# A change to a kernel

A Trainium2 kernel in raw Bass. Each change is traced through the code before it is run; then its result is given, and at the end why.

## The inputs

From the reference program:

~~~python
kernel_name = 'mk_hybrid_d1_jaxref_r4_7e269e'
~~~

The reference program's inputs, by name, type and shape:

~~~text
L0_attn_a_x: float32 [2, 2048, 256]
L0_attn_a_W_attn: float32 [256, 768]
L0_attn_a_W_proj: float32 [256, 256]
L0_attn_b_Wq: float32 [256, 256]
L0_attn_b_bq: float32 [256]
L0_attn_b_Wk: float32 [256, 256]
L0_attn_b_bk: float32 [256]
L0_attn_b_Wv: float32 [256, 256]
L0_attn_b_bv: float32 [256]
L0_attn_b_Wo: float32 [256, 256]
L0_attn_b_bo: float32 [256]
L0_attn_b_gamma: float32 [256]
L0_attn_b_beta: float32 [256]
L0_ffn_w1: float32 [1024, 256]
L0_ffn_b1: float32 [1024]
L0_ffn_w2: float32 [256, 1024]
L0_ffn_b2: float32 [256]
~~~

## The kernel

This version passes the check below. Parts that the changes do not touch are left out, as marked.

~~~python
from contextlib import ExitStack
import numpy as np
import concourse.bass as bass
from concourse import mybir
ALU = mybir.AluOpType
ACT = mybir.ActivationFunctionType
AX = mybir.AxisListType
F32 = mybir.dt.float32
F32R = mybir.dt.float32r
BF16 = mybir.dt.bfloat16
P = 128
B, T, D = 2, 2048, 256
H, HD = 16, 16
FF = 1024
KT = D // P
HT = FF // P
CH = 512
NC = T // CH
TB = CH // P
GH = 4
NG = H // GH
GROUPS = B * NG
STRIP = P // GH
SUMS = H * CH // P
BLOCKS = T // P
SCALE = HD ** -0.5
EPS = 1e-5
MASK = -1e37
PAIRS = 4
MROW = PAIRS * HD
ECHOIC, DECAY_LENGTH = 16, 512
SPAN = DECAY_LENGTH - 1
BAND = SPAN // P + 1
DECAY_COLS = (BAND + 1) * P
LEAD = 0.5
MBANKS, EBANKS = 3, 3
# ... lines 37 to 43 left out
def row_of(vector):
    return vector.rearrange("(a n) -> a n", a=1)
def columns_of(vector):
    return vector.rearrange("(t p) -> p t", p=P)
def phase_semaphores(nc, ctx, name):
    taken = []
    def give_back():
        nc.clear_and_free_semaphores(taken)
        nc.all_engine_barrier()
    def take(n):
        taken.append(nc.alloc_semaphore(name=f"{name}_{n}"))
        return taken[-1]
    ctx.callback(give_back)
    return take
def setup(nc, io, keep):
    with ExitStack() as ctx:
        sb = lambda n, s, d: ctx.enter_context(nc.sbuf_tensor(n, s, d))
# ... lines 61 to 65 left out
        turned = ctx.enter_context(nc.psum_tensor("w_turned", [P, 4, CH], F32))
# ... lines 67 to 72 left out
        block = ctx.enter_context(nc.Block())
        @block.sync
        def _(sp):
            sp.dma_start(w1[:, :, :], io["w1"].rearrange("(t p) d -> p t d", p=P)).then_inc(w_loaded, 16)
            sp.dma_start(w2[:, :, :], io["w2"].rearrange("(t p) d -> p t d", p=P)).then_inc(w_loaded, 16)
            with nc.allow_non_contiguous_dma(reason="biases as columns, once"):
                sp.dma_start(keep["b1"][:, :], columns_of(io["b1"])).then_inc(const_loaded, 16)
                sp.dma_start(keep["b2"][:, :], columns_of(io["b2"])).then_inc(const_loaded, 16)
            sp.dma_start(keep["decay"][:, :], io["decay"]).then_inc(const_loaded, 16)
            sp.wait_ge(const_loaded, 48)
        @block.gpsimd
        def _(pool):
            pool.memset(ident[:, :], 0.0).then_inc(zeroed, 1)
            pool.memset(identr[:, :].bitcast(F32), 0.0).then_inc(zeroed, 1)
            pool.memset(keep["mask_q"][:, :].bitcast(F32), 0.0).then_inc(zeroed, 1)
            pool.memset(keep["mask_k"][:, :].bitcast(F32), 0.0).then_inc(zeroed, 1)
            pool.memset(keep["ones_strip"][:, 0:HD], 0.0).then_inc(zeroed, 1)
            pool.memset(keep["ones_strip"][:, HD:STRIP], 1.0).then_inc(zeroed, 1)
            pool.wait_ge(zeroed, 6)
            for m in (ident, identr):
                pool.affine_select(out=m[:, :], in_=m[:, :].bitcast(F32), compare_op=ALU.not_equal, fill=1.0, base=0,
                                   pattern=[[-1, P]], channel_multiplier=1).then_inc(ident_ready, 1)
            pool.affine_select(out=keep["mask_q"][:, :], in_=keep["mask_q"][:, :].bitcast(F32), compare_op=ALU.is_ge,
                               fill=MASK, base=0, pattern=[[-1, P]], channel_multiplier=1).then_inc(ident_ready, 1)
            pool.affine_select(out=keep["mask_k"][:, :], in_=keep["mask_k"][:, :].bitcast(F32), compare_op=ALU.is_ge,
                               fill=MASK, base=0, pattern=[[1, P]], channel_multiplier=-1).then_inc(ident_ready, 1)
        @block.vector
        def _(dve):
            dve.wait_ge(w_loaded, 32)
            for w, s, n, tiles, alpha in ((w1, sign1, D, HT, keep["alpha1"]), (w2, sign2, FF, KT, keep["alpha2"])):
                step = 4 * (w is w2)
                below = neg[:, :, :].rearrange("p a b -> p (a b)").rearrange("p (t d) -> p t d", t=tiles)
                dve.tensor_reduce(alpha[:, :], w[:, :, :], AX.X, ALU.add,
                                  apply_absolute_value=True).then_inc(sign_step, 1)
                dve.wait_ge(sign_step, step + 1)
                dve.tensor_scalar(alpha[:, :], alpha[:, :], 1.0 / n, None, ALU.mult).then_inc(sign_step, 1)
                dve.wait_ge(sign_step, step + 2)
                dve.tensor_scalar(below, w[:, :, :], 0.0, None, ALU.is_lt).then_inc(sign_step, 1)
                dve.wait_ge(sign_step, step + 3)
                dve.scalar_tensor_tensor(out=s[:, :, :], in0=w[:, :, :], scalar=0.0, in1=below,
                                         op0=ALU.is_gt, op1=ALU.subtract).then_inc(sign_step, 1)
                dve.wait_ge(sign_step, step + 4)
            dve.sem_inc(signs_ready, 1)
            for n in range(8):
                dve.wait_ge(w_turned, n + 1)
                if n < 4:
                    kt, half = n // 2, n % 2
                    dst = keep["w1s"][:, kt, half * CH:(half + 1) * CH]
                    dve.tensor_copy(dst, turned[:, n % 4, :]).then_inc(w_kept, 1)
                else:
                    ht = 2 * (n - 4)
                    dst = keep["w2s"][:, ht:ht + 2, :]
                    dve.tensor_copy(dst, turned[:, n % 4, :].rearrange("p (a d) -> p a d", a=2)).then_inc(w_kept, 1)
        @block.tensor
        def _(pe):
            pe.wait_ge(ident_ready, 1)
            pe.wait_ge(signs_ready, 1)
            for n in range(8):
                if n >= 4:
                    pe.wait_ge(w_kept, n - 3)
                for q in range(4):
                    if n < 4:
                        kt, half = n // 2, n % 2
                        src = sign1[:, 4 * half + q, kt * P:(kt + 1) * P]
                    else:
                        ht = 2 * (n - 4) + q // 2
                        src = sign2[:, q % 2, ht * P:(ht + 1) * P]
                    mm = pe.transpose(turned[:, n % 4, q * P:(q + 1) * P], src, ident[:, :])
                mm.then_inc(w_turned, 1)
# ... lines 142 to 149 left out
def halves_variance(dve, var, half):
    return dve.scalar_tensor_tensor(out=var, in0=half[:, 0, :], scalar=0.25, in1=half[:, 1, :],
                                    op0=ALU.mult, op1=ALU.add)
def projections(nc, name, x_dram, weights, biases, v_ones, keep, dram):
    with ExitStack() as ctx:
        sb = lambda n, s, d: ctx.enter_context(nc.sbuf_tensor(f"{name}_{n}", s, d))
        ps = lambda n, s: ctx.enter_context(nc.psum_tensor(f"{name}_{n}", s, F32))
        sm = phase_semaphores(nc, ctx, name)
        wqkv = sb("wqkv", [P, KT, 3 * D], F32)
        bqk = sb("bqk", [P, 2 * KT], F32)
# ... lines 160 to 179 left out
        block = ctx.enter_context(nc.Block())
        M = 2 * KT
        STORE = 16 * (8 + NG)
        N_W = 16 * (len(weights) + 3 * bool(biases))
        @block.sync
        def _(sp):
            for src, (a, z) in weights:
                sp.dma_start(wqkv[:, :, a:z], src.rearrange("(t p) n -> p t n", p=P)).then_inc(w_in, 16)
            if biases:
                with nc.allow_non_contiguous_dma(reason="biases as columns, once"):
                    sp.dma_start(bqk[:, 0:KT], columns_of(biases[0])).then_inc(w_in, 16)
                    sp.dma_start(bqk[:, KT:M], columns_of(biases[1])).then_inc(w_in, 16)
                sp.dma_start(bv[:, :], row_of(biases[2]).to_broadcast([P, D])).then_inc(w_in, 16)
            for par in range(2):
                sp.sem_inc(stored[par], STORE)
            def store(b, c):
                G, par = NC * b + c, c % 2
                sp.wait_ge(hi_ready, M * G + M)
                sp.wait_ge(lo_ready, M * G + 2 * M)
                for hl, t in ((0, qk_hi), (1, qk_lo)):
                    for a in range(2):
                        for qk in range(2):
                            dst = dram["qk"][b, :, hl, qk, :, c * CH:(c + 1) * CH]
                            dst = dst.rearrange("(m a) p t -> a p m t", a=2)[a]
                            sp.dma_start(dst, t[64 * a:64 * a + 64, par, KT * qk:KT * qk + KT, :].bitcast(F32))\
                              .then_inc(stored[par], 16)
                sp.wait_ge(v_kept, G + 2)
                for gh in range(NG):
                    sp.dma_start(dram["v"][b, gh, c].rearrange("p (t j e) -> p t j e", t=TB, j=GH),
                                 vt[:, par, :, GH * gh:GH * gh + GH, :]).then_inc(stored[par], 16)
            with sp.Fori(0, B) as b:
                for c in range(NC):
                    sp.wait_ge(xn_ready, NC * b + c + 1)
                    sp.dma_start(x[:, c % 2, :, :], x_dram[b, c]).then_inc(x_in[c % 2], 16)
                    if c >= 1:
                        store(b, c - 1)
                store(b, NC - 1)
            for par in range(2):
                sp.wait_ge(stored[par], STORE * (B * NC // 2 + 1))
        @block.gpsimd
        def _(pool):
            for par in range(2):
                pool.memset(vt[:, par, :, :, HD:STRIP], 1.0 if v_ones else 0.0).then_inc(vt_filled, 1)
        @block.vector
        def _(dve):
            dve.sem_inc(xn_ready, 2)
            dve.sem_inc(lo_ready, M)
            dve.sem_inc(v_kept, 1)
            dve.wait_ge(w_in, N_W)
            dve.wait_ge(vt_filled, 2)
            def normalise(b, c):
                G, par = NC * b + c, c % 2
                dve.wait_ge(x_in[par], 16 * (2 * b + c // 2 + 1))
                for t in range(TB):
                    s = dve.bn_stats(stats[:, par, t, :], x[:, par, t, :])
                s.then_inc(chain, 1)
                dve.wait_ge(chain, 4 * G + 1)
                halves_sums(dve, stats[:, par, :, :], mean[:, par, :], half).then_inc(chain, 1)
                dve.wait_ge(chain, 4 * G + 2)
                halves_terms(dve, mean[:, par, :], half).then_inc(chain, 1)
                dve.wait_ge(chain, 4 * G + 3)
                halves_variance(dve, var[:, par, :], half).then_inc(var_ready, 1)
                dve.wait_ge(sd_ready, G + 1)
                dve.reciprocal(rs[:, par, :], sd[:, par, :]).then_inc(chain, 1)
                dve.wait_ge(chain, 4 * G + 4)
                dve.wait_ge(turned, G + 1)
                for t in range(TB):
                    s = dve.tensor_scalar(xn[:, par, t, :], x[:, par, t, :], mean[:, par, t:t + 1],
                                          rs[:, par, t:t + 1], ALU.subtract, ALU.mult)
                s.then_inc(xn_ready, 1)
            def finish(b, c):
                G, par = NC * b + c, c % 2
                dve.wait_ge(stored[par], STORE * (2 * b + c // 2 + 1))
                for m in range(M):
                    dve.wait_ge(hi_ready, M * G + m + 1)
                    dve.scalar_tensor_tensor(out=qk_lo[:, par, m, :], in0=pqk[:, m, :],
                                             scalar=bqk[:, m:m + 1] if biases else 0.0,
                                             in1=qk_hi[:, par, m, :].bitcast(F32), op0=ALU.add,
                                             op1=ALU.subtract).then_inc(lo_ready, 1)
                dve.wait_ge(v_done, G + 3)
                for t in range(TB):
                    src = pv[:, t, :].rearrange("p (h e) -> p h e", e=HD)
                    if biases:
                        s = dve.tensor_tensor(vt[:, par, t, :, 0:HD], src,
                                              bv[:, :].rearrange("p (h e) -> p h e", e=HD), ALU.add)
                    else:
                        s = dve.tensor_copy(vt[:, par, t, :, 0:HD], src)
                s.then_inc(v_kept, 1)
            with dve.Fori(0, B) as b:
                normalise(b, 0)
                for c in range(NC):
                    if c + 1 < NC:
                        normalise(b, c + 1)
                    finish(b, c)
        @block.scalar
        def _(act):
            act.sem_inc(xt_ready, 1)
            act.wait_ge(w_in, N_W)
            def root(b, c):
                G, par = NC * b + c, c % 2
                act.wait_ge(var_ready, G + 1)
                act.activation(sd[:, par, :], var[:, par, :], ACT.Sqrt).then_inc(sd_ready, 1)
            with act.Fori(0, B) as b:
                root(b, 0)
                for c in range(NC):
                    G, par = NC * b + c, c % 2
                    act.wait_ge(turned, G + 3)
                    act.wait_ge(v_done, G + 1)
                    act.activation(xt[:, par, :, :], pt[:, :, :], ACT.Copy).then_inc(xt_ready, 1)
                    if c + 1 < NC:
                        root(b, c + 1)
                    act.wait_ge(stored[par], STORE * (2 * b + c // 2 + 1))
                    for m in range(M):
                        act.wait_ge(qk_done, M * G + m + 1)
                        if biases:
                            act.activation(qk_hi[:, par, m, :], pqk[:, m, :], ACT.Identity,
                                           bias=bqk[:, m:m + 1]).then_inc(hi_ready, 1)
                        else:
                            act.activation(qk_hi[:, par, m, :], pqk[:, m, :], ACT.Copy).then_inc(hi_ready, 1)
        @block.tensor
        def _(pe):
            pe.sem_inc(turned, 2)
            pe.sem_inc(v_done, 2)
            pe.wait_ge(w_in, N_W)
            def turn(b, c):
                G, par = NC * b + c, c % 2
                pe.wait_ge(xn_ready, G + 3)
                pe.wait_ge(xt_ready, G + 1)
                for t in range(TB):
                    for kt in range(KT):
                        mm = pe.transpose(pt[:, kt, t * P:(t + 1) * P], xn[:, par, t, kt * P:(kt + 1) * P],
                                          keep["ident"][:, :])
                mm.then_inc(turned, 1)
            with pe.Fori(0, B) as b:
                turn(b, 0)
                for c in range(NC):
                    G, par = NC * b + c, c % 2
                    pe.wait_ge(xt_ready, G + 2)
                    for m in range(M):
                        pe.wait_ge(lo_ready, M * G + m + 1)
                        for kt in range(KT):
                            mm = pe.matmul(pqk[:, m, :], wqkv[:, kt, m * P:(m + 1) * P], xt[:, par, kt, :],
                                           start=(kt == 0), stop=(kt == KT - 1))
                        mm.then_inc(qk_done, 1)
                        if m == 1 and c + 1 < NC:
                            turn(b, c + 1)
                    pe.wait_ge(v_kept, G + 1)
                    for t in range(TB):
                        for kt in range(KT):
                            mm = pe.matmul(pv[:, t, :], xt[:, par, kt, t * P:(t + 1) * P],
                                           wqkv[:, kt, 2 * D:3 * D], start=(kt == 0), stop=(kt == KT - 1))
                    mm.then_inc(v_done, 1)
E_UNITS = GH * sum(TB * (c + 1) for c in range(NC))
M_UNITS = E_UNITS
KBS = E_UNITS // GH
BAND_UNITS = GH * sum(min(TB * (c + 1), TB + BAND) for c in range(NC))
def attention_plan(weights, rest, ahead):
    e, m = [], []
    for c in range(NC):
        last = TB * (c + 1) - 1
        for kb in range(last + 1):
            e += [(60.0 + CH - P * max(0, kb - TB * c), ("S", c, kb, j)) for j in range(GH)]
            if kb >= 1:
                e.append((0.0, ("PV", c, kb - 1)))
        e += [(0.0, ("PV", c, last)), (0.0, ("O", c))]
    n = 0
    for c in range(NC):
        units = []
        for qb in range(TB):
            for j in range(GH):
                for piece in range(c + 1):
                    units.append((60.0 + (CH if piece < c else P * (qb + 1)), ("M", n, c, qb, j, piece)))
                    n += 1
        m += units + [(0.0, ("MF", c)), (400.0, ("MT", c)), (400.0, ("MC", c))]
    m = spaced(m)
    total_e, total_m = sum(x for x, _ in e), sum(x for x, _ in m)
    timed, at = [], 0.0
    for cost, item in e if weights else ():
        at += cost
        timed.append((at / total_e, 0, len(timed), item))
    at = 0.0
    for cost, item in m:
        at += cost
        t = at / total_m - LEAD
        if t < 0 and ahead:
            timed.append((1 + t, 2, len(timed), (item[0], 1, *item[1:])))
        if t >= 0 and rest:
            timed.append((t, 1, len(timed), (item[0], 0, *item[1:])))
    return [item for _, _, _, item in sorted(timed)]
def spaced(m):
    out, late = [], []
    for cost, item in m:
        if item[0] in ("MT", "MC"):
            late.append([3 if item[0] == "MT" else 6, item])
            continue
        out.append((cost, item))
        for x in late:
# ... lines 377 to 382 left out
def attention(nc, name, decayed, keep, dram):
    with ExitStack() as ctx:
        sb = lambda n, s, d: ctx.enter_context(nc.sbuf_tensor(f"{name}_{n}", s, d))
        ps = lambda n, s: ctx.enter_context(nc.psum_tensor(f"{name}_{n}", s, F32))
        sm = phase_semaphores(nc, ctx, name)
        kop = sb("kop", [P, 2, GH, T], F32R)
        qop = sb("qop", [P, 2, GH, T], F32R)
        va = sb("va", [P, 2, BLOCKS, GH, STRIP], F32)
        wt = sb("wt", [P, 2, GH, CH], F32)
        wd = sb("wd", [P, 2, GH, CH], F32) if decayed else None
        mpart = sb("mpart", [P, NC, GH * TB, NC], F32)
        mneg = sb("mneg", [P, NC, GH * TB], F32)
        mrow = sb("mrow", [GH * TB, NC, P], F32R)
        y = sb("y", [P, 2, CH], F32)
        pm, pe_, po, px = ps("pm", [P, MBANKS, CH]), ps("ps", [P, EBANKS, CH]), ps("po", [P, CH]), ps("px", [P, CH])
        qk_in = [[sm(f"qk_in{i}{c}") for c in range(NC)] for i in range(2)]
        m_in = [sm(f"m_in{c}") for c in range(NC)]
        v_in, padded, rows_ready = [sm("v_in0"), sm("v_in1")], [sm("padded0"), sm("padded1")], sm("rows_ready")
        m_scores, m_reduced, m_final = sm("m_scores"), sm("m_reduced"), sm("m_final")
        x_written, x_read, mrow_ready = sm("x_written"), sm("x_read"), sm("mrow_ready")
        e_scores, e_weights, w_decayed = sm("e_scores"), sm("e_weights"), sm("w_decayed")
        pv_done, o_kept = sm("pv_done"), sm("o_kept")
        y_out = [sm(f"y_out{i}") for i in range(2)]
        block = ctx.enter_context(nc.Block())
        qk_g = dram["qk"].rearrange("b g h q (j d) t -> (b g) h q d j t", d=HD)
        v_g = dram["v"].rearrange("b g c p e -> (b g) p c e")
        y_g = dram["y"].rearrange("b g c p t -> (b g) c p t")
        QK_LOADS = 16 * (2 * PAIRS + 1)
        M_DMAS = 16 * GH
        STEP = attention_plan(True, True, True)
        FIRST = attention_plan(False, False, True)
        LAST = attention_plan(True, True, False)
        AHEAD = sum(item[0] == "MT" for item in FIRST)
        def steps(eng, step):
            step(-1, -1, 1, FIRST)
            with eng.Fori(0, GROUPS // 2 - 1) as i:
                for u in range(2):
                    step(2 * i + u, i, u, STEP)
            step(GROUPS - 2, GROUPS // 2 - 1, 0, STEP)
            step(GROUPS - 1, GROUPS // 2 - 1, 1, LAST)
        def maxima(g, i, par, d):
            return (par, i) if d == 0 else (1 - par, i + par)
        @block.sync
        def _(sp):
            for i in range(2):
                sp.sem_inc(y_out[i], 16)
            for c in range(NC):
                sp.sem_inc(m_in[c], M_DMAS)
            def load(g, par):
                for c in range(NC):
                    cols = slice(c * CH, (c + 1) * CH)
                    for r in range(PAIRS):
                        rows = slice(r * HD, (r + 1) * HD)
                        sp.dma_start(kop[rows, par, :, cols].bitcast(F32), qk_g[g, r % 2, 1, :, :, cols]).then_inc(qk_in[par][c], 16)
                        sp.dma_start(qop[rows, par, :, cols].bitcast(F32), qk_g[g, r // 2, 0, :, :, cols]).then_inc(qk_in[par][c], 16)
                    sp.dma_start(qop[MROW:MROW + 1, par, :, cols].bitcast(F32), kop[96:97, par, :, cols].bitcast(F32)).then_inc(qk_in[par][c], 16)
                sp.dma_start(va[:, par, :, :, :].rearrange("p (c t) j e -> p c (t j e)", c=NC), v_g[g])\
                  .then_inc(v_in[par], 16)
            def step(g, i, par, plan):
                for item in plan:
                    if item[0] == "MC":
                        _, d, c = item
                        mpar, _ = maxima(g, i, par, d)
                        sp.wait_ge(x_read, NC * (g + d) + c + 2)
                        for j in range(GH):
                            sp.dma_start(qop[MROW:MROW + 1, mpar, j, c * CH:(c + 1) * CH].bitcast(F32),
                                         mrow[TB * j:TB * j + TB, c, :].bitcast(F32)).then_inc(m_in[c], 16)
                    if item[0] == "O":
                        c = item[1]
                        sp.wait_ge(o_kept, NC * g + c + 2)
                        sp.dma_start(y_g[g, c], y[:, c % 2, :]).then_inc(y_out[c % 2], 16)
                if plan is STEP and not (isinstance(g, int) and g == GROUPS - 2):
                    sp.wait_ge(e_scores, E_UNITS * (g + 1))
                    sp.wait_ge(pv_done, KBS * (g + 1) + 2)
                    load(g + 2, par)
            sp.wait_ge(padded[0], 2)
            load(0, 0)
            sp.wait_ge(padded[1], 2)
            load(1, 1)
            steps(sp, step)
            for i in range(2):
                sp.wait_ge(y_out[i], 16 * (GROUPS * NC // 2 + 1))
        @block.gpsimd
        def _(pool):
            for par in range(2):
                pool.memset(kop[64:P, par, :, :].bitcast(F32), 0.0).then_inc(rows_ready, 1)
                pool.wait_ge(rows_ready, par + 1)
                pool.memset(kop[MROW:MROW + 1, par, :, :].bitcast(F32), 1.0).then_inc(padded[par], 1)
            if decayed:
                def step(g, i, par, plan):
                    seen = done = 0
                    for item in plan:
                        if item[0] != "S":
                            continue
                        _, c, kb, j = item
                        seen += 1
                        if TB * c - kb > BAND:
                            continue
                        kq = (seen - 1) // GH
                        a, z, u = band_columns(c, kb)
                        pool.wait_ge(e_weights, E_UNITS * g + seen + EBANKS)
                        pool.wait_ge(pv_done, KBS * g + kq + 1)
                        pool.tensor_tensor(wd[:, kq % 2, j, a:z], wt[:, kq % 2, j, a:z],
                                           keep["decay"][:, u:u + z - a], ALU.mult).then_inc(w_decayed, 1)
                        done += 1
                steps(pool, step)
        @block.scalar
        def _(act):
            act.sem_inc(e_weights, EBANKS)
            act.sem_inc(o_kept, 1)
            def step(g, i, par, plan):
                seen = 0
                for item in plan:
                    if item[0] == "S":
                        _, c, kb, j = item
                        a = P * max(0, kb - TB * c)
                        kq = seen // GH
                        act.wait_ge(e_scores, E_UNITS * g + seen + 1)
                        act.wait_ge(pv_done, KBS * g + kq + 1)
                        act.activation(wt[:, kq % 2, j, a:CH], pe_[:, seen % EBANKS, 0:CH - a], ACT.Exp,
                                       scale=SCALE).then_inc(e_weights, 1)
                        seen += 1
                    if item[0] == "O":
                        c = item[1]
                        act.wait_ge(pv_done, KBS * g + seen // GH + 2)
                        act.wait_ge(y_out[c % 2], 16 * (2 * g + c // 2 + 1))
                        act.activation(y[:, c % 2, :], po[:, :], ACT.Copy).then_inc(o_kept, 1)
            steps(act, step)
        @block.vector
        def _(dve):
            for par in range(2):
                dve.memset(qop[64:P, par, :, :].bitcast(F32), 0.0).then_inc(padded[par], 1)
            dve.sem_inc(m_reduced, MBANKS)
            dve.sem_inc(x_read, 1)
            def step(g, i, par, plan):
                for item in plan:
                    if item[0] == "M":
                        _, d, n, c, qb, j, piece = item
                        w = CH if piece < c else P * (qb + 1)
                        dve.wait_ge(m_scores, M_UNITS * (g + d) + n + 1)
                        dve.tensor_reduce(mpart[:, c, TB * j + qb, piece:piece + 1], pm[:, n % MBANKS, 0:w],
                                          AX.X, ALU.max).then_inc(m_reduced, 1)
                    if item[0] == "MF":
                        _, d, c = item
                        dve.wait_ge(m_reduced, M_UNITS * (g + d) + GH * sum(TB * (a + 1) for a in range(c + 1)) + MBANKS)
                        dve.tensor_reduce(mneg[:, c, :], mpart[:, c, :, 0:c + 1], AX.X, ALU.max,
                                          negate=True).then_inc(m_final, 1)
                    if item[0] == "MC":
                        _, d, c = item
                        dve.wait_ge(x_written, NC * (g + d) + c + 1)
                        dve.wait_ge(m_in[c], M_DMAS * (g + d + 1))
                        dve.tensor_copy(mrow[:, c, :], px[0:GH * TB, 0:P]).then_inc(x_read, 1)
            steps(dve, step)
        @block.tensor
        def _(pe):
            pe.sem_inc(pv_done, 2)
            for par in range(2):
                pe.wait_ge(padded[par], 2)
            def step(g, i, par, plan):
                e = kq = band = 0
                for item in plan:
                    if item[0] == "M":
                        _, d, n, c, qb, j, piece = item
                        mpar, before = maxima(g, i, par, d)
                        if (qb, j, piece) == (0, 0, 0):
                            pe.wait_ge(qk_in[mpar][c], QK_LOADS * (before + 1))
                        w = CH if piece < c else P * (qb + 1)
                        bank = n % MBANKS
                        pe.wait_ge(m_reduced, M_UNITS * (g + d) + max(n + 1, MBANKS))
                        q0 = c * CH + qb * P
                        mm = pe.matmul(pm[:, bank, 0:w], qop[:, mpar, j, q0:q0 + P],
                                       kop[:, mpar, j, piece * CH:piece * CH + w], start=True, stop=piece < c)
                        if piece == c:
                            mm = pe.matmul(pm[:, bank, w - P:w], keep["identr"][:, :], keep["mask_q"][:, :],
                                           start=False, stop=True)
                        mm.then_inc(m_scores, 1)
                    if item[0] == "MT":
                        _, d, c = item
                        pe.wait_ge(m_final, NC * (g + d) + c + 1)
                        pe.wait_ge(x_read, NC * (g + d) + c + 1)
                        pe.matmul(px[0:GH * TB, 0:P], mneg[:, c, :], keep["ident"][:, :], start=True, stop=True)\
                          .then_inc(x_written, 1)
                    if item[0] == "S":
                        _, c, kb, j = item
                        if kb == 0 and j == 0:
                            pe.wait_ge(m_in[c], M_DMAS * (g + 2))
                            if c == 0:
                                pe.wait_ge(v_in[par], 16 * (i + 1))
                        a = P * max(0, kb - TB * c)
                        bank = e % EBANKS
                        pe.wait_ge(e_weights, E_UNITS * g + max(e + 1, EBANKS))
                        diagonal = kb >= TB * c
                        mm = pe.matmul(pe_[:, bank, 0:CH - a], kop[:, par, j, kb * P:(kb + 1) * P],
                                       qop[:, par, j, c * CH + a:(c + 1) * CH], start=True, stop=not diagonal)
                        if diagonal:
                            mm = pe.matmul(pe_[:, bank, 0:P], keep["identr"][:, :], keep["mask_k"][:, :],
                                           start=False, stop=True)
                        mm.then_inc(e_scores, 1)
                        e += 1
                    if item[0] == "PV":
                        _, c, kb = item
                        a = P * max(0, kb - TB * c)
                        last = kb == TB * (c + 1) - 1
                        in_band = TB * c - kb <= BAND
                        pe.wait_ge(e_weights, E_UNITS * g + GH * (kq + 1) + EBANKS)
                        if kb == 0:
                            pe.wait_ge(o_kept, NC * g + c + 1)
                        if decayed:
                            for j in range(GH):
                                mm = pe.matmul(po[STRIP * j:STRIP * (j + 1), a:CH], keep["ones_strip"][:, :],
                                               wt[:, kq % 2, j, a:CH], start=(kb == 0), stop=False)
                            if in_band:
                                band += GH
                                pe.wait_ge(w_decayed, BAND_UNITS * g + band)
                                a, z, _ = band_columns(c, kb)
                                for j in range(GH):
                                    mm = pe.matmul(po[STRIP * j:STRIP * (j + 1), a:z], va[:, par, kb, j, :],
                                                   wd[:, kq % 2, j, a:z], start=False, stop=last)
                        else:
                            for j in range(GH):
                                mm = pe.matmul(po[STRIP * j:STRIP * (j + 1), a:CH], va[:, par, kb, j, :],
                                               wt[:, kq % 2, j, a:CH], start=(kb == 0), stop=last)
                        mm.then_inc(pv_done, 1)
                        kq += 1
            steps(pe, step)
def band_columns(c, kb):
    a = P * max(0, kb - TB * c)
    z = min(CH, P * (kb - TB * c + BAND + 1))
    return a, z, P * (TB * c - kb) + a
def output_projection(nc, name, x_src, x_dst, xn_dst, w, norm, keep, dram):
    with ExitStack() as ctx:
        sb = lambda n, s, d: ctx.enter_context(nc.sbuf_tensor(f"{name}_{n}", s, d))
        sm = phase_semaphores(nc, ctx, name)
        wp = sb("wp", [P, NG, D], F32)
        bo, gamma, beta = sb("bo", [P, D], F32), sb("gamma", [P, D], F32), sb("beta", [P, D], F32)
# ... lines 618 to 631 left out
        pp = ctx.enter_context(nc.psum_tensor(f"{name}_pp", [P, 2, TB, D], F32))
        zeroed, w_in = sm("zeroed"), sm("w_in")
        y_in, x_in = ([sm(f"{n}{i}") for i in range(2)] for n in ("y_in", "x_in"))
        s_in, r_out, r_in = ([sm(f"{n}{i}") for i in range(2)] for n in ("s_in", "r_out", "r_in"))
        part_ready, yn_ready = sm("part_ready"), sm("yn_ready")
        projected, p_read, chain = sm("projected"), sm("p_read"), sm("chain")
        var_ready, sd_ready, xb_ready = sm("var_ready"), sm("sd_ready"), sm("xb_ready")
        xo_ready, xn_ready = sm("xo_ready"), sm("xn_ready")
        stored = [sm(f"stored{i}") for i in range(2)]
        block = ctx.enter_context(nc.Block())
        NW = 16 * (GH + 3 * bool(norm))
        NORMS = 2 if norm else 1
        LINKS = 4 * NORMS + bool(norm)
        @block.sync
        def _(sp):
            sp.wait_ge(zeroed, 1)
            for j in range(GH):
                sp.dma_start(wp[STRIP * j:STRIP * j + HD, :, :],
                             w.rearrange("(g j d) n -> j d g n", j=GH, d=HD)[j]).then_inc(w_in, 16)
            if norm:
                for t, src in zip((bo, gamma, beta), norm):
                    sp.dma_start(t[:, :], row_of(src).to_broadcast([P, D])).then_inc(w_in, 16)
            for par in range(2):
                sp.sem_inc(stored[par], 32)
                sp.sem_inc(r_out[par], 16)
            def store(b, c):
                G, par = NC * b + c, c % 2
                sp.wait_ge(xo_ready, G + 3)
                sp.dma_start(x_dst[b, c], xo[:, par, :, :]).then_inc(stored[par], 16)
                sp.wait_ge(xn_ready, G + 1)
                sp.dma_start(xn_dst[b, c], xn[:, par, :, :]).then_inc(stored[par], 16)
            def load_sums(b, c):
                G, par = NC * b + c, c % 2
                sp.wait_ge(part_ready, G + 1)
                for g in range(NG):
                    src = dram["y"][b, g, c].rearrange("(j r) (s t) -> r j s t", j=GH, t=SUMS)[HD]
                    dst = sums[g * STRIP:(g + 1) * STRIP, par, :]
                    sp.dma_start(dst, src).then_inc(s_in[par], 16)
            def load(b, c):
                G, par = NC * b + c, c % 2
                before = 2 * b + c // 2
                sp.wait_ge(part_ready, G + 3)
                sp.dma_start(dram["part"][b, c], part[:, par, :]).then_inc(r_out[par], 16)
                sp.wait_ge(yn_ready, G + 1)
                sp.dma_start(y[:, par, :, :], dram["y"][b, :, c].rearrange("g p t -> p g t")).then_inc(y_in[par], 16)
                sp.wait_ge(r_out[par], 16 * (before + 2))
                for j in range(GH):
                    src = dram["part"][b, c].rearrange("(g j s) t -> j g (s t)", j=GH, g=NG)[j]
                    src = src.rearrange("(o g) q -> o g q", o=1).to_broadcast([STRIP, NG, CH])
                    sp.dma_start(spread[STRIP * j:STRIP * (j + 1), par, :, :], src).then_inc(r_in[par], 16)
            with sp.Fori(0, B) as b:
                load_sums(b, 0)
                load(b, 0)
                load_sums(b, 1)
                for c in range(NC):
                    G, par = NC * b + c, c % 2
                    if c + 1 < NC:
                        load(b, c + 1)
                    if c + 2 < NC:
                        load_sums(b, c + 2)
                    sp.wait_ge(xo_ready, G + 1)
                    sp.dma_start(x[:, par, :, :], x_src[b, c]).then_inc(x_in[par], 16)
                    if c >= 1:
                        store(b, c - 1)
                store(b, NC - 1)
            for par in range(2):
                sp.wait_ge(stored[par], 32 * (B * NC // 2 + 1))
        @block.gpsimd
        def _(pool):
            pool.memset(wp[:, :, :], 0.0).then_inc(zeroed, 1)
            pool.wait_ge(w_in, NW)
            if norm:
                with pool.Fori(0, B) as b:
                    for c in range(NC):
                        G, par = NC * b + c, c % 2
                        pool.wait_ge(x_in[par], 16 * (2 * b + c // 2 + 1))
                        pool.wait_ge(xo_ready, G + 1)
                        for t in range(TB):
                            s = pool.tensor_tensor(xb[:, par, t, :], x[:, par, t, :], beta[:, :], ALU.add)
                        s.then_inc(xb_ready, 1)
        @block.tensor
        def _(pe):
            pe.sem_inc(projected, 2)
            pe.wait_ge(w_in, NW)
            with pe.Fori(0, B) as b:
                for c in range(NC):
                    G, par = NC * b + c, c % 2
                    pe.wait_ge(yn_ready, G + 3)
                    pe.wait_ge(p_read if norm else xo_ready, G + 1)
                    for t in range(TB):
                        for g in range(NG):
                            mm = pe.matmul(pp[:, par, t, :], yn[:, par, g, t * P:(t + 1) * P], wp[:, g, :],
                                           start=(g == 0), stop=(g == NG - 1))
                    mm.then_inc(projected, 1)
        @block.scalar
        def _(act):
            with act.Fori(0, B) as b:
                for c in range(NC):
                    G, par = NC * b + c, c % 2
                    for n in range(NORMS):
                        act.wait_ge(var_ready, NORMS * G + n + 1)
                        act.activation(sd[:, par, :], var[:, par, :], ACT.Sqrt).then_inc(sd_ready, 1)
        @block.vector
        def _(dve):
            dve.sem_inc(p_read, 2)
            dve.sem_inc(xo_ready, 2)
            dve.wait_ge(w_in, NW)
            def moments(G, par, src, n):
# ... lines 740 to 742 left out
                s.then_inc(chain, 1)
                dve.wait_ge(chain, first)
                halves_sums(dve, stats, mean[:, par, :], half).then_inc(chain, 1)
                dve.wait_ge(chain, first + 1)
                halves_terms(dve, mean[:, par, :], half).then_inc(chain, 1)
                dve.wait_ge(chain, first + 2)
                halves_variance(dve, var[:, par, :], half).then_inc(var_ready, 1)
                dve.wait_ge(sd_ready, NORMS * G + n + 1)
                dve.reciprocal(rs[:, par, :], sd[:, par, :]).then_inc(chain, 1)
                dve.wait_ge(chain, first + 3)
            def invert(b, c):
                G, par = NC * b + c, c % 2
                dve.wait_ge(s_in[par], 16 * NG * (2 * b + c // 2 + 1))
                dve.wait_ge(r_out[par], 16 * (2 * b + c // 2 + 1))
                dve.reciprocal(part[:, par, :], sums[:, par, :]).then_inc(part_ready, 1)
# ... lines 758 to 808 left out
def feed_forward(nc, name, x_src, xn_src, dst, keep):
    with ExitStack() as ctx:
        sb = lambda n, s, d: ctx.enter_context(nc.sbuf_tensor(f"{name}_{n}", s, d))
        ps = lambda n, s: ctx.enter_context(nc.psum_tensor(f"{name}_{n}", s, F32))
        sm = phase_semaphores(nc, ctx, name)
        x = sb("x", [P, 2, TB, D], F32)
        xn = sb("xn", [P, 2, TB, D], F32)
# ... lines 816 to 826 left out
        block = ctx.enter_context(nc.Block())
        @block.sync
        def _(sp):
            for par in range(2):
                sp.sem_inc(stored[par], 16)
            def store(b, c):
                sp.wait_ge(xo_ready, NC * b + c + 3)
                sp.dma_start(dst[b, c], xo[:, c % 2, :, :]).then_inc(stored[c % 2], 16)
            with sp.Fori(0, B) as b:
                for c in range(NC):
                    G, par = NC * b + c, c % 2
                    sp.wait_ge(turned, G + 1)
                    sp.dma_start(xn[:, par, :, :], xn_src[b, c]).then_inc(xn_in[par], 16)
                    sp.wait_ge(xo_ready, G + 1)
                    sp.dma_start(x[:, par, :, :], x_src[b, c]).then_inc(x_in[par], 16)
                    if c >= 1:
                        store(b, c - 1)
                store(b, NC - 1)
            for par in range(2):
                sp.wait_ge(stored[par], 16 * (B * NC // 2 + 1))
        @block.tensor
        def _(pe):
            pe.sem_inc(turned, 2)
            pe.sem_inc(g_used, 2)
            pe.sem_inc(back, 1)
            def turn(b, c):
                G, par = NC * b + c, c % 2
                pe.wait_ge(xn_in[par], 16 * (2 * b + c // 2 + 1))
                pe.wait_ge(lo_ready, G + 1)
                for t in range(TB):
                    for kt in range(KT):
                        mm = pe.transpose(pt[:, kt, t * P:(t + 1) * P], xn[:, par, t, kt * P:(kt + 1) * P],
                                          keep["ident"][:, :])
                mm.then_inc(turned, 1)
            def hidden(G, par, h):
                pe.wait_ge(g_ready, HT * G + h + 1)
                n = 0
                for kt in range(KT):
                    for part in (xt_hi, xt_lo):
                        mm = pe.matmul(ph[:, h % 2, :], keep["w1s"][:, kt, h * P:(h + 1) * P], part[:, par, kt, :],
                                       start=(n == 0), stop=(n == 2 * KT - 1))
                        n += 1
                mm.then_inc(h_done, 1)
            def output(G, h):
                pe.wait_ge(g_lo_ready, HT * G + h + 3)
                if h == 0:
                    pe.wait_ge(o_kept, G + 1)
                for part, ready in ((g_hi, g_hi_ready), (g_lo, g_lo_ready)):
                    for kt in range(KT):
                        mm = pe.matmul(po[:, kt, :], keep["w2s"][:, h, kt * P:(kt + 1) * P], part[:, h % 2, :],
                                       start=(h == 0 and part is g_hi), stop=(h == HT - 1 and part is g_lo))
                mm.then_inc(g_used, 1)
            with pe.Fori(0, B) as b:
                turn(b, 0)
                for c in range(NC):
                    G, par = NC * b + c, c % 2
                    pe.wait_ge(hi_ready, G + 1)
                    pe.wait_ge(lo_ready, G + 2)
                    for h in range(HT):
                        hidden(G, par, h)
                        if h >= 1:
                            output(G, h - 1)
                        if h == 4 and c + 1 < NC:
                            turn(b, c + 1)
                    output(G, HT - 1)
                    pe.wait_ge(o_kept, G + 2)
                    pe.wait_ge(xo_ready, G + 2)
                    for t in range(TB):
                        for kt in range(KT):
                            mm = pe.transpose(pb[:, t, kt * P:(kt + 1) * P], o[:, kt, t * P:(t + 1) * P],
                                              keep["ident"][:, :])
                    mm.then_inc(back, 1)
        @block.scalar
        def _(act):
            act.sem_inc(g_ready, 2)
            act.sem_inc(o_kept, 1)
            with act.Fori(0, B) as b:
                for c in range(NC):
                    G, par = NC * b + c, c % 2
                    act.wait_ge(turned, G + 3)
                    act.activation(xt_hi[:, par, :, :], pt[:, :, :], ACT.Copy).then_inc(hi_ready, 1)
                    for h in range(HT):
                        act.wait_ge(h_done, HT * G + h + 1)
                        act.wait_ge(g_lo_ready, HT * G + h + 1)
                        act.activation(g[:, h % 2, :], ph[:, h % 2, :], ACT.Gelu, bias=keep["b1"][:, h:h + 1],
                                       scale=keep["alpha1"][:, h:h + 1]).then_inc(g_ready, 1)
                    act.wait_ge(g_used, HT * G + HT + 2)
                    act.wait_ge(back, G + 1)
                    for kt in range(KT):
                        s = act.activation(o[:, kt, :], po[:, kt, :], ACT.Identity, bias=keep["b2"][:, kt:kt + 1],
                                           scale=keep["alpha2"][:, kt:kt + 1])
                    s.then_inc(o_kept, 1)
        @block.vector
        def _(dve):
            dve.sem_inc(lo_ready, 1)
            dve.sem_inc(g_lo_ready, 2)
            dve.sem_inc(xo_ready, 2)
            def add(b, c):
                G, par = NC * b + c, c % 2
                dve.wait_ge(back, G + 2)
                dve.wait_ge(x_in[par], 16 * (2 * b + c // 2 + 1))
                dve.wait_ge(stored[par], 16 * (2 * b + c // 2 + 1))
                dve.tensor_tensor(xo[:, par, :, :], pb[:, :, :], x[:, par, :, :], ALU.add).then_inc(xo_ready, 1)
            with dve.Fori(0, B) as b:
                for c in range(NC):
                    G, par = NC * b + c, c % 2
                    dve.wait_ge(hi_ready, G + 1)
                    dve.tensor_tensor(xt_lo[:, par, :, :], pt[:, :, :], xt_hi[:, par, :, :].bitcast(F32),
                                      ALU.subtract).then_inc(lo_ready, 1)
                    for h in range(HT):
                        dve.wait_ge(g_ready, HT * G + h + 3)
                        dve.wait_ge(g_used, HT * G + h + 1)
                        dve.tensor_copy(g_hi[:, h % 2, :], g[:, h % 2, :]).then_inc(g_hi_ready, 1)
                        dve.wait_ge(g_hi_ready, HT * G + h + 1)
                        dve.tensor_tensor(g_lo[:, h % 2, :], g[:, h % 2, :], g_hi[:, h % 2, :].bitcast(F32),
                                          ALU.subtract).then_inc(g_lo_ready, 1)
                    add(b, c)
INPUTS = ["L0_attn_a_x", "L0_attn_a_W_attn", "L0_attn_a_W_proj", "L0_attn_b_Wq", "L0_attn_b_bq", "L0_attn_b_Wk",
          "L0_attn_b_bk", "L0_attn_b_Wv", "L0_attn_b_bv", "L0_attn_b_Wo", "L0_attn_b_bo", "L0_attn_b_gamma",
          "L0_attn_b_beta", "L0_ffn_w1", "L0_ffn_b1", "L0_ffn_w2", "L0_ffn_b2"]
def build(nc, t, decay, out):
    def chunks(a):
        return a.rearrange("b (c t p) d -> b c p t d", t=TB, p=P)
    with ExitStack() as ctx:
        def dram(n, shape, dt):
            return nc.dram_tensor(n, shape, dt, kind="Internal").ap()
        def sb(n, shape, dt):
            return ctx.enter_context(nc.sbuf_tensor(n, shape, dt))
# ... lines 955 to 983 left out
def kernel(**inputs):
# ... lines 985 to 988 left out
    t = {n: nc.dram_tensor(f"in_{n}", arrays[f"in_{n}"].shape, F32, kind="ExternalInput").ap() for n in INPUTS}
    arrays["decay_table"] = decay_table()
    decay = nc.dram_tensor("decay_table", arrays["decay_table"].shape, F32, kind="ExternalInput").ap()
    out = nc.dram_tensor("out", (B, T, D), F32, kind="ExternalOutput").ap()
# ... lines 993 to 996 left out
~~~

## The check

Each version is built for the chip and then run in the instruction-level simulator with its race detector on. The run must end, and the outputs must be finite and agree with the reference within bounds. A version can fail by a data race, a semaphore race, a deadlock, NaN or inf, wrong values, a read of memory that it has not written, or a refusal by the build. The simulator fills memory that was never written with NaN and refuses most reads of bytes that still belong to an earlier tile. The race detector takes semaphore waits and drains, with what follows from them, as order. Queue order serves between TensorE's matmuls and transposes, except in the row-tile case below; on another engine it does not order a compute instruction's write after an earlier compute instruction's read, whatever the distance. It also counts as data races, when nothing orders them, two engines on one PSUM bank and 32-partition quadrant, reads included; two matmuls from different row tiles of one tiling mode into one bank and quadrant; and two Pool instructions in which different Q7 cores both read or both write the same 16 partitions, the cores being counted from each operand's start partition. A wait on an engine's compute instruction covers its earlier compute instructions. Most reads of SBUF or PSUM bytes last written under another tensor's name are refused, padding included.

## Change 1, to the kernel above

~~~diff
--- before.py
+++ after.py
@@ -397,10 +397,12 @@
         pm, pe_, po, px = ps("pm", [P, MBANKS, CH]), ps("ps", [P, EBANKS, CH]), ps("po", [P, CH]), ps("px", [P, CH])
         qk_in = [[sm(f"qk_in{i}{c}") for c in range(NC)] for i in range(2)]
         m_in = [sm(f"m_in{c}") for c in range(NC)]
-        v_in, padded, rows_ready = [sm("v_in0"), sm("v_in1")], [sm("padded0"), sm("padded1")], sm("rows_ready")
+        v_in = [sm("v_in0"), sm("v_in1")]
+        q_padded, k_padded = ([sm(f"{n}{i}") for i in range(2)] for n in ("q_padded", "k_padded"))
         m_scores, m_reduced, m_final = sm("m_scores"), sm("m_reduced"), sm("m_final")
         x_written, x_read, mrow_ready = sm("x_written"), sm("x_read"), sm("mrow_ready")
         e_scores, e_weights, w_decayed = sm("e_scores"), sm("e_weights"), sm("w_decayed")
+        w_masked = sm("w_masked")
         pv_done, o_kept = sm("pv_done"), sm("o_kept")
         y_out = [sm(f"y_out{i}") for i in range(2)]
         block = ctx.enter_context(nc.Block())
@@ -420,6 +422,10 @@
                     step(2 * i + u, i, u, STEP)
             step(GROUPS - 2, GROUPS // 2 - 1, 0, STEP)
             step(GROUPS - 1, GROUPS // 2 - 1, 1, LAST)
+        def pad(eng, t, par, padded):
+            for c in range(NC):
+                eng.memset(t[MROW:P, par, :, c * CH:(c + 1) * CH].bitcast(F32), 1.0 if t is kop else 0.0)\
+                   .then_inc(padded, 1)
         def maxima(g, i, par, d):
             return (par, i) if d == 0 else (1 - par, i + par)
         @block.sync
@@ -428,14 +434,17 @@
                 sp.sem_inc(y_out[i], 16)
             for c in range(NC):
                 sp.sem_inc(m_in[c], M_DMAS)
-            def load(g, par):
+            def load(g, par, first):
                 for c in range(NC):
                     cols = slice(c * CH, (c + 1) * CH)
                     for r in range(PAIRS):
                         rows = slice(r * HD, (r + 1) * HD)
                         sp.dma_start(kop[rows, par, :, cols].bitcast(F32), qk_g[g, r % 2, 1, :, :, cols]).then_inc(qk_in[par][c], 16)
                         sp.dma_start(qop[rows, par, :, cols].bitcast(F32), qk_g[g, r // 2, 0, :, :, cols]).then_inc(qk_in[par][c], 16)
-                    sp.dma_start(qop[MROW:MROW + 1, par, :, cols].bitcast(F32), kop[96:97, par, :, cols].bitcast(F32)).then_inc(qk_in[par][c], 16)
+                    if first:
+                        sp.wait_ge(q_padded[par], c + 1)
+                    sp.dma_start(qop[MROW:MROW + 1, par, :, cols].bitcast(F32),
+                                 qop[96:97, par, :, cols].bitcast(F32)).then_inc(qk_in[par][c], 16)
                 sp.dma_start(va[:, par, :, :, :].rearrange("p (c t) j e -> p c (t j e)", c=NC), v_g[g])\
                   .then_inc(v_in[par], 16)
             def step(g, i, par, plan):
@@ -454,20 +463,16 @@
                 if plan is STEP and not (isinstance(g, int) and g == GROUPS - 2):
                     sp.wait_ge(e_scores, E_UNITS * (g + 1))
                     sp.wait_ge(pv_done, KBS * (g + 1) + 2)
-                    load(g + 2, par)
-            sp.wait_ge(padded[0], 2)
-            load(0, 0)
-            sp.wait_ge(padded[1], 2)
-            load(1, 1)
+                    load(g + 2, par, False)
+            load(0, 0, True)
+            load(1, 1, True)
             steps(sp, step)
             for i in range(2):
                 sp.wait_ge(y_out[i], 16 * (GROUPS * NC // 2 + 1))
         @block.gpsimd
         def _(pool):
-            for par in range(2):
-                pool.memset(kop[64:P, par, :, :].bitcast(F32), 0.0).then_inc(rows_ready, 1)
-                pool.wait_ge(rows_ready, par + 1)
-                pool.memset(kop[MROW:MROW + 1, par, :, :].bitcast(F32), 1.0).then_inc(padded[par], 1)
+            for t, par, padded in ((kop, 0, k_padded), (qop, 1, q_padded), (kop, 1, k_padded)):
+                pad(pool, t, par, padded[par])
             if decayed:
                 def step(g, i, par, plan):
                     seen = done = 0
@@ -485,6 +490,21 @@
                         pool.tensor_tensor(wd[:, kq % 2, j, a:z], wt[:, kq % 2, j, a:z],
                                            keep["decay"][:, u:u + z - a], ALU.mult).then_inc(w_decayed, 1)
                         done += 1
+                steps(pool, step)
+            else:
+                def step(g, i, par, plan):
+                    seen = 0
+                    for item in plan:
+                        if item[0] != "S":
+                            continue
+                        _, c, kb, j = item
+                        seen += 1
+                        if kb < TB * c or j < GH - 1:
+                            continue
+                        pool.wait_ge(e_weights, E_UNITS * g + seen + EBANKS)
+                        block = wt[:, (seen // GH - 1) % 2, :, P * (kb - TB * c):P * (kb - TB * c + 1)]
+                        pool.affine_select(out=block, in_=block, compare_op=ALU.is_ge, fill=0.0, base=0,
+                                           pattern=[[0, GH], [1, P]], channel_multiplier=-1).then_inc(w_masked, 1)
                 steps(pool, step)
         @block.scalar
         def _(act):
@@ -510,8 +530,7 @@
             steps(act, step)
         @block.vector
         def _(dve):
-            for par in range(2):
-                dve.memset(qop[64:P, par, :, :].bitcast(F32), 0.0).then_inc(padded[par], 1)
+            pad(dve, qop, 0, q_padded[0])
             dve.sem_inc(m_reduced, MBANKS)
             dve.sem_inc(x_read, 1)
             def step(g, i, par, plan):
@@ -536,15 +555,19 @@
         @block.tensor
         def _(pe):
             pe.sem_inc(pv_done, 2)
-            for par in range(2):
-                pe.wait_ge(padded[par], 2)
             def step(g, i, par, plan):
-                e = kq = band = 0
+                e = kq = band = masked = 0
                 for item in plan:
                     if item[0] == "M":
                         _, d, n, c, qb, j, piece = item
                         mpar, before = maxima(g, i, par, d)
                         if (qb, j, piece) == (0, 0, 0):
+                            if plan is FIRST:
+                                pe.wait_ge(k_padded[0], c + 1)
+                                pe.wait_ge(q_padded[0], c + 1)
+                            elif plan is STEP and d == 1 and par == 0:
+                                pe.wait_ge(k_padded[1], c + 1)
+                                pe.wait_ge(q_padded[1], c + 1)
                             pe.wait_ge(qk_in[mpar][c], QK_LOADS * (before + 1))
                         w = CH if piece < c else P * (qb + 1)
                         bank = n % MBANKS
@@ -571,7 +594,7 @@
                         a = P * max(0, kb - TB * c)
                         bank = e % EBANKS
                         pe.wait_ge(e_weights, E_UNITS * g + max(e + 1, EBANKS))
-                        diagonal = kb >= TB * c
+                        diagonal = decayed and kb >= TB * c
                         mm = pe.matmul(pe_[:, bank, 0:CH - a], kop[:, par, j, kb * P:(kb + 1) * P],
                                        qop[:, par, j, c * CH + a:(c + 1) * CH], start=True, stop=not diagonal)
                         if diagonal:
@@ -599,6 +622,9 @@
                                     mm = pe.matmul(po[STRIP * j:STRIP * (j + 1), a:z], va[:, par, kb, j, :],
                                                    wd[:, kq % 2, j, a:z], start=False, stop=last)
                         else:
+                            if kb >= TB * c:
+                                masked += 1
+                                pe.wait_ge(w_masked, NC * TB * g + masked)
                             for j in range(GH):
                                 mm = pe.matmul(po[STRIP * j:STRIP * (j + 1), a:CH], va[:, par, kb, j, :],
                                                wt[:, kq % 2, j, a:CH], start=(kb == 0), stop=last)
~~~

### Trace

1. The diff, hunk by hunk.
- Semaphores: `padded` and `rows_ready` go; `q_padded[2]`, `k_padded[2]` and `w_masked` come.
- New `pad`: four memsets per call on partitions `MROW:P` = 64..127, one per chunk, 1.0 for `kop`, 0.0 for `qop`.
- `load` takes `first`; the DMA that zeroes `qop` row 64 now reads `qop[96:97]`, behind `q_padded[par] >= c + 1` when `first`.
- SP's waits on `padded` go.
- Pool pads `kop` 0, `qop` 1, `kop` 1.
- Pool, not decayed: `affine_select` in place on the diagonal block of `wt`, incrementing `w_masked`.
- DVE pads `qop` 0 only.
- PE: the `padded` waits go; new waits on `k_padded`/`q_padded` at the first "M" of a chunk.
- PE "S": `mask_k` is added only when `decayed`.
- PE "PV", not decayed: a wait on `w_masked`.

2. Values of the padding. `kop` rows 64..127 are 1.0; `qop` rows 65..127 are 0.0 and no DMA writes them. Their products are 0. Row 64 gives 1.0 times `qop` row 64, as before. Row 96 of `qop` is 0.0, so the zeroing DMA still copies zeros. The contraction is unchanged.

3. Pad against the loads. The operand DMAs write rows 0..63 (`PAIRS * HD` = 64), the memsets rows 64..127, so the removed SP waits guarded no shared bytes there. The row-64 DMA reads row 96 and writes row 64 of chunk c; `sp.wait_ge(q_padded[par], c + 1)` covers the memset of that chunk. `q_padded[0]` has DVE as its only source and `q_padded[1]` Pool, values 1..4 in order. Later loads follow these waits on the SP queue. Each memset covers its own columns, parity or tensor, so neighbouring Pool memsets share no bytes. `QK_LOADS` stays 16 x 9 = 144.

4. Which "M" chunks lie in FIRST? Costs per chunk are the sum of 60 + width: c=0: 4 x (188+316+444+572) = 6080; c=1: 6080 + 16 x 572 = 15232; c=2: 24384; c=3: 33536. The total is 79232 plus up to 3200 for MT/MC (`spaced` is partly left out), so the half lies near 40000 to 41200. Chunk 2 starts near 22000 and chunk 3 near 47000. FIRST therefore holds the starts of chunks 0, 1, 2, and chunk 3 starts with d=0.

5. Is `kop` parity 0, chunk 3, ordered before PE reads it? In FIRST, PE waits `k_padded[0] >= 1, 2, 3`. The item (c=3, 0, 0, 0) comes at g=0, par=0, d=0, where neither new branch applies. Its piece 3 reads `kop[:, 0, j, 1536:...]`, written by Pool's fourth memset. Before the first piece PE waits `qk_in[0][3] >= 144`. One of those DMAs was issued after `q_padded[0] >= 4`, which orders DVE's memset but not Pool's. Another route: in the same step the d=1 "M" of chunk 0 has time 1 + t near 0.5, and waits `k_padded[1] >= 1`, Pool's ninth memset, which covers the fourth. The d=0 piece (c=3, qb=0, j=0, piece=3) has t = (about 47000 + 3 x 572 + 188)/82432 - 0.5, roughly 0.09. That is earlier than 0.5, so this route comes too late.

6. A remaining route: PE waits on Pool's compute. "PV" (c=0, kb=0) waits `w_masked >= 1` (or `w_decayed >= 4` when decayed, since kb=0 is in band). That Pool instruction follows all twelve memsets, and a wait on an engine's compute instruction covers its earlier compute instructions. Time of that item: total_e = 4 x (chunk 0: 572+444+316+188 = 1520; then 3808, 6096, 8384) = 79232. PV(0,0) follows S of kb=1: 4 x (572+444) = 4064, t = 0.051. The start of chunk 3: items up to it cost 6080+15232+24384 = 45696, plus at most 2400, plus 572. Total 82432 with MT/MC costs: t between 0.061 and 0.09; without them 46268/79232 - 0.5 = 0.084. The first read of chunk 3 of `kop` is three pieces later still, at t above 0.08. PV(0,0) at 0.051 precedes it on the PE queue, so all pads of both parities are ordered. The same wait covers `kop` 1 chunk 3 at g=1. The gap of step 5 is shut, though not by a `k_padded` wait.

7. Deadlock? The waits ask at most 4 of four increments; repeats at g=2, 4, 6 pass at once. `w_masked`: Pool counts kb >= 4c with j=3, 4 per chunk, 16 per group, equal to `NC * TB`. PE's `masked` runs 1..16 in the same order. At g=0, kb=0: seen=4, Pool waits `e_weights >= 7`, the fourth exp after the preset 3. At g=7 the last wait is 128 of 128. PE issues S of kb+1 before PV of kb; those need `e_weights` from ACT, which needs `pv_done >= kq + 1`, preset 2. No cycle appears.

8. Slot and order of the select. seen=4 gives slot 0, and ACT wrote kq=0 in slot 0; seen=8 gives slot 1. KBS = 40 is even. PE reads after `w_masked`. ACT rewrites the slot at kq+2 after `pv_done >= kq + 3`, the PV of kq, which followed the select. Consecutive selects use alternate slots with all 128 partitions from 0. The operand is F32 SBUF, shape [128, 4, 128], matching `pattern=[[0, GH], [1, P]]`; columns a..a+128 were all written by the exp. The name `block` is local to `step`, and the decorators keep the outer one.

9. Mask sense. The expression is column minus partition, kept where >= 0: query >= key, as for `mask_k`. The sums come through the ones in `va` on the masked `wt`.

10. Can the unmasked exp overflow? Above the diagonal ACT now computes exp(0.25 x (s - m)), where m is the causal maximum (`mask_q` is kept). For query 0, m is a single score, so s - m can be positive. Overflow of fp32 needs s - m above about 355. Queries and keys are projections of normalised x over 16 dimensions. With unit-scale weights (entries of deviation 16) scores would have deviation near 1000 and would overflow; with weights scaled by 1/sqrt(D) the deviation is near 4 and they would not. `setup_inputs` is not printed, so the scale is unknown. The kernel splits q and k into hi and lo parts and takes exact maxima, which points to large scores. An inf would be replaced by `fill=0.0` before any matmul, but it would stand in `wt` on the way, at g=0, chunk 0.

11. Weighing. No race or deadlock follows from the printed lines; the thinnest ordering is PE's read of `kop` 0 chunk 3, closed by `pe.wait_ge(w_masked, ...)` or `w_decayed` at PV(0,0). The open risk is an inf in `wt` from the unmasked exp, which depends on unseen input scale and is overwritten before it reaches an output. The forecast is a pass, with inf on the way as the first alternative.

Verdict before the run: it passes the check (chance of passing: 57 in 100).

### Result

The version failed with a data race.

~~~text
RaceCondition: Serialization hazard (Pool instruction with Q7 core 0 writing SBUF partitions 64-79 then Pool instruction with Q7 core 4 writing SBUF partitions 64-79): the earlier instruction is Pool instruction #29 and engine Pool is only synchronized with Pool instructions through #25 when the current instruction issues; two Q7 cores both reading, or both writing, the same 16 SBUF partitions at the same time can corrupt data and hang the Pool engine (seen on trn2 hardware). Make the Pool engine wait for the earlier instruction's completion before it issues the current one.
Earlier instruction:
I-2941 :  PL Memset out=[dt.float32@att_a_kop_set+1058304:[[16384, 64], [2048, 4], [1, 512]]] mode=Const constant=1065353216  update:S[att_a_k_padded1]++1
Current instruction:
I-2961 :  PL TensorTensor wait:S[att_a_pv_done]>=R[Pool_tmp_2958] out=[dt.float32@att_a_wd_set:[[4096, 128], [1, 512]]] in=[dt.float32@att_a_wt_set:[[4096, 128], [1, 512]], dt.float32@decay_set:[[640, 128], [1, 512]]] op=AluOpType.mult  update:S[att_a_w_decayed]++1
~~~

## Trying a fix

The message sets Pool memset #29 against the first decay `tensor_tensor`. Offset 1058304 is 64 x 16384 + 8192 + 1536: `kop` partition 64, parity 1, chunk 3, the last pad. Counted from each start partition, core 0 writes partitions 64-79 in the memset and core 4 in the multiply. Pool reaches only #25, the fourth `q_padded[1]` memset, through SP's load wait, `m_in`, PE and ACT. The change removed PE's `padded` waits and SP's wait on `padded[1]`, which had ordered every pad before any score. Nothing before the multiply waits for `k_padded[1]`. Pool can be given its own completion wait between pads and compute. One wait before `if decayed` also protects the new `affine_select`, which starts at partition 0; a wait on PE would needlessly delay parity 0.

~~~diff
--- before.py
+++ after.py
@@ -474,4 +474,5 @@
             for t, par, padded in ((kop, 0, k_padded), (qop, 1, q_padded), (kop, 1, k_padded)):
                 pad(pool, t, par, padded[par])
+            pool.wait_ge(k_padded[1], NC)
             if decayed:
                 def step(g, i, par, plan):
~~~

`k_padded[1]` receives exactly four increments, all from Pool, so the wait ends; it covers #29 and, as earlier Pool instructions, the other eleven pads. Both compute branches follow it. The pads share one start partition and hence one core mapping. No new cycle appears, since the memsets wait for nothing. What remains is behind this fault: the undecayed phase's unmasked exp could give inf before the select replaces it, and its `w_masked` path has not run yet. Chance of passing: 82 in 100.

The patched version passed the check.

The run confirms that Pool's wait on its last pad removes the reported hazard and that the later phases pass too; the patched version was not run on a chip. It cures the fault and undoes no part of the change. It gives up only the overlap of Pool's first compute instruction with the `kop` parity 1 pads. The same line stands before the `affine_select` branch; no run tested that branch without it.

## Why change 1 failed

The check's rule decides: different Q7 cores may not both write the same 16 partitions unordered, cores being counted from each operand's start partition; shared bytes are not needed. Before the change, `pe.wait_ge(padded[par], 2)` for both parities stood before any matmul, and its order reached Pool through ACT's `e_weights`. The Trainium skill, "GPSIMD Engine Reference", agrees that consecutive Pool instructions are no barrier between cores.

The trace in hindsight. No step visited the Pool boundary between the last `pad` memset and the first compute instruction. Step 3 said that "neighbouring Pool memsets share no bytes", testing bytes and only memset against memset. It also set aside the removed SP waits on bytes alone, though `sp.wait_ge(padded[1], 2)` carried order back to Pool through `m_in`. Step 6 found that Pool's compute "follows all twelve memsets" and used this for PE's reads, never asking what orders it on Pool itself. Step 8 compared select with select only. The printed start partitions, `MROW:P` against `wd[:, ...]`, and the check's Q7 rule showed the hazard, so step 11's "No race or deadlock follows from the printed lines" was false.

The unmasked exp of step 10 remains in the patched version, and no inf was reported for these inputs; other inputs were not run.

To carry over. When a change removes or delays waits on Pool's setup memsets, check each later Pool instruction whose output starts at a different partition but covers some of the partitions that they write, and trace whether a wait, direct or through other engines, reaches the last memset's completion.
